# A change to a kernel

A Trainium2 kernel in raw Bass. Each change is traced through the code before it is run; then its result is given, and at the end why.

## The inputs

From the reference program:

~~~python
kernel_name = 'mk_adj_resnorm_d1_adj_r2_350559'
_drawn_inputs = setup_inputs
def setup_inputs(seed: int=0):
    np.random.seed(seed)
    _w = jnp.asarray
    def _rec_inputs():
        import jax
        import jax.numpy as jnp
        _gk = jax.random.key(seed)
        x = -0.006082 + 1.001 * jax.random.normal(jax.random.fold_in(_gk, 1), (32, 256, 64), jnp.float32)
        _a = jax.random.bernoulli(jax.random.fold_in(_gk, 2), 0.0078125, (32, 256, 256))
        _a = jnp.logical_or(_a, jnp.swapaxes(_a, -1, -2))
        _a = jnp.logical_or(_a, jnp.eye(256, dtype=bool))
        _af = _a.astype(jnp.float32)
        _af = _af * jax.random.uniform(jax.random.fold_in(_gk, 3), (32, 256, 256), jnp.float32, 0.05, 4.42607)
        adj = _af
        return (x, adj)
    x, adj = _rec_inputs()
    def _L0_gnn_setup():
        import jax, jax.numpy as jnp
        import numpy as np
        key = jax.random.key(seed)
        ks = jax.random.split(key, 6)
        B, N, F, H, O = (2, 256, 64, 192, 64)
        x = jax.random.normal(ks[0], (B, N, F), dtype=jnp.float32)
        adj = jax.random.normal(ks[1], (B, N, N), dtype=jnp.float32)
        W1 = jax.random.normal(ks[2], (2 * F, H), dtype=jnp.float32) * (1.0 / np.sqrt(2 * F))
        b1 = jax.random.normal(ks[3], (H,), dtype=jnp.float32) * 0.02
        W2 = jax.random.normal(ks[4], (H, O), dtype=jnp.float32) * (1.0 / np.sqrt(H))
        b2 = jax.random.normal(ks[5], (O,), dtype=jnp.float32) * 0.02
        return {'x': x, 'adj': adj, 'W1': W1, 'b1': b1, 'W2': W2, 'b2': b2}
    _L0_gnn_all = _L0_gnn_setup()
    _L0_gnn_in = {k: v for k, v in _L0_gnn_all.items() if k in ('W1', 'b1', 'W2', 'b2')}
    del _L0_gnn_all
    return {'x': x, 'adj': adj, 'L0_gnn_W1': _L0_gnn_in['W1'], 'L0_gnn_b1': _L0_gnn_in['b1'], 'L0_gnn_W2': _L0_gnn_in['W2'], 'L0_gnn_b2': _L0_gnn_in['b2']}
def setup_inputs(seed=0):
    import zlib
    import numpy as np
    out = dict(_drawn_inputs(seed))
    spreads = {}
    factors = {'L0_gnn_b1': 3.735}
    for name, (base, spread) in spreads.items():
        noise = np.random.default_rng([zlib.crc32(name.encode()), seed]).standard_normal(out[name].shape)
        drawn = base * np.exp(spread * noise) if base else spread * noise
        out[name] = jnp.asarray(drawn.astype(out[name].dtype))
    for name, factor in factors.items():
        out[name] = (out[name] * factor).astype(out[name].dtype)
    return out
~~~

## The kernel

This version passes the check below. Parts that the changes do not touch are left out, as marked.

~~~python
from contextlib import ExitStack
from itertools import groupby
import numpy as np
import concourse.bass as bass
from concourse import mybir
ALU = mybir.AluOpType
ACT = mybir.ActivationFunctionType
F32 = mybir.dt.float32
BF16 = mybir.dt.bfloat16
F16 = mybir.dt.float16
I32 = mybir.dt.int32
AX = mybir.AxisListType
GRAPHS, N, F, H, O = 32, 256, 64, 192, 64
EPS = 1e-5
P = 128
NT = N // P
PAIRS = GRAPHS // 2
HT = H - P
TILES = 2 * NT
X_CHUNKS = 4
TOP = 15
KEY_CAP = 15
# ... lines 23 to 27 left out
OWN, OTHER = 2, 1
SMALL, NSMALL = 6, 6
CAPS = [118, 96, 72, 48, 28, 16, 10] + [SMALL] * NSMALL
BIG_SLOTS = len(CAPS) - NSMALL
PIECES = ([("own", j, P, 1) for j in range(OWN)] + [("other", 0, P, 1)] + [("rest", s, CAPS[s], 1) for s in range(BIG_SLOTS)]
          + [("small", BIG_SLOTS, SMALL, NSMALL)])
# ... lines 34 to 41 stand in the diff
CLAMPED = 1
assert all(UNITS["main"][i] == [i] for i in range(CLAMPED))
def whole(piece):
# ... lines 45 to 57 stand in the diff
        if whole(i):
            HOT_START[i] = HOT_COLS
            HOT_COLS += TILES * P
    for i in pieces:
        if not whole(i):
            HOT_START[i] = HOT_COLS
# ... lines 64 to 69 stand in the diff
    p = np.arange(P)[:, None]
    earlier = p < np.arange(P)[None, :]
    arrays = dict(
        half=(np.float16, dict(
            places=np.broadcast_to(np.arange(P)[None, :] - P, (P, P)),
# ... lines 75 to 100 left out
        at = 0
# ... lines 102 to 106 left out
WEIGHTS = dict(w1at=(0, P), w1am=(P, P), w1bt=(2 * P, P), w1bm=(3 * P, P), w1v=(4 * P, HT), b1=(4 * P + HT, 2),
# ... lines 108 to 111 left out
        both = np.zeros((2, P // 2, 2, a.shape[1]), np.float32)
# ... lines 113 to 122 left out
class Pair:
    def __init__(self, i, offset, general=False):
        base = PAIRS if general else 0
        self.n = 2 * i + (offset + base)
        self.half = i + (offset + base) // 2
        self.side = offset % 2
        self.data = 2 * i + offset
        self.general = general
        self.i, self.offset = i, offset
    def follows(self, k):
        return not isinstance(self.n, int) or self.n >= k
    def last(self):
        return self.general or isinstance(self.n, int) and self.n == PAIRS - 1
    def at(self, distance):
        return Pair(self.i, self.offset + distance, self.general)
def build(nc, x, x_pairs, xT, adj, weights, half, single, order, general_consts, out):
    with ExitStack() as ctx:
        def sb(name, shape, dt=F32):
            return ctx.enter_context(nc.sbuf_tensor(name, shape, dt))
        def banks(name, n=1):
            return ctx.enter_context(nc.psum_tensor(name, [P, 512 * n], F32))
        def sem(name):
            return ctx.enter_context(nc.semaphore(name))
        def both_sems(name):
            return [sem(f"{name}{s}") for s in range(2)]
        def both(name, shape, dt=F32):
            return [sb(f"{name}{s}", shape, dt) for s in range(2)]
# ... lines 150 to 154 left out
        places = const("places")
        ident16, before, small_marks = const("ident16"), const("before"), const("small_marks")
        first_beyond = const("first_beyond")
        ident = sb("ident", [P, P], BF16)
# ... lines 159 to 189 left out
        deg = both("deg", [P, TILES])
        above = sb("above", [P, TILES, LIMITS], BF16)
        given = sb("given", [P, TILES])
        excess16 = both("excess16", [P, TILES], BF16)
        beyond, over = sb("beyond", [P, PAIRS * TILES]), sb("over", [P, PAIRS * TILES])
        over_junk, over_sum = sb("over_junk", [1, PAIRS * TILES]), sb("over_sum", [1, 1])
# ... lines 196 to 203 stand in the diff
        hot = both("hot", [P, HOT_COLS], BF16)
        xb = both("xb", [P, TILES, F])
        db = both("db", [P, TILES, F])
        xs = sb("xs", [P, N])
        vh = both("vh", [P, TILES, H], F16)
        vl = both("vl", [P, TILES, H], F16)
        vf = sb("vf", [P, TILES, H])
        u_sb = both("u_sb", [P, GROUPS, P])
        taken = [sb(f"taken{i}", [P, TILES, P]) for i in range(CLAMPED)]
        sums = both("sums", [P, GROUPS, P])
        small, small_sum = sb("small", [P, GROUPS, SMALL, NSMALL]), sb("small_sum", [P, GROUPS, SMALL])
# ... lines 215 to 233 left out
        ring = [banks(f"ring{i}", 2) for i in range(BUFFERS)]
# ... lines 235 to 261 left out
        over_ready = sem("over_ready")
# ... lines 263 to 269 stand in the diff
        slots_copied = sem("slots_copied")
        excess_ready = sem("excess_ready")
        db_ready, xb_ready = sem("db_ready"), sem("xb_ready")
        xs_ready, xs_copied = sem("xs_ready"), sem("xs_copied")
        u_ready = {"main": sem("u_main_ready"), "tail": sem("u_tail_ready")}
        u_copied = {"main": sem("u_main_copied"), "tail": sem("u_tail_copied")}
# ... lines 276 to 278 left out
        hot_ready = sem("hot_ready")
# ... lines 280 to 286 stand in the diff
        y_ready, y_copied = sem("y_ready"), sem("y_copied")
# ... lines 288 to 295 left out
        over_all = sem("over_all")
# ... lines 297 to 321 stand in the diff
        def run(eng, body, last=14):
# ... lines 323 to 332 left out
        def general_loop(eng, needed, body, after=None):
# ... lines 334 to 342 left out
        def _(eng):
# ... lines 344 to 351 left out
            def load_x(pair):
                if not pair.general and pair.follows(2):
                    eng.wait_ge(xb_ready, pair.n - 1)
                    eng.wait_ge(xs_ready, pair.n - 1)
# ... lines 356 to 598 left out
        def _(eng):
            eng.wait_ge(consts_ready, 1)
            eng.activation(idle_act[:, :], ones32[:, 0:1], ACT.Sqrt)
            def sum_chunk(c):
                eng.wait_ge(x_all_loaded[c], 16)
# ... lines 604 to 609 stand in the diff
                    eng.wait_ge(slots_ready, 2 * (pair.n - 1) + g + 1)
                eng.copy(maskT[:, g * NT:g * NT + NT, :].rearrange("p t r -> p (t r)"),
                         (bx1, bx2)[g][:, :]).then_inc(maskT_copied, 1)
            def copy_slots(pair, g):
                if not pair.general and pair.follows(1):
                    eng.wait_ge(hot_ready, NPIECES * pair.n)
# ... lines 616 to 618 left out
            def copy_xs(pair):
                eng.wait_ge(xs_ready, pair.n + 1)
# ... lines 621 to 623 left out
                eng.copy(xs[:, :], bx2[:, 0:N]).then_inc(xs_copied, 1)
            def copy_u_main(pair):
# ... lines 626 to 630 left out
                for g, b in enumerate((bx0, bx2)):
                    last = eng.activation(u_sb[pair.side][:, NT + g * NT:2 * NT + g * NT, :].rearrange("p c r -> p (c r)"),
                                          b[:, 0:N], ACT.Identity, bias=b1s[scaled(pair)][:, 0:1])
                last.then_inc(u_copied["main"], 1)
            def copy_u_tail(pair):
# ... lines 636 to 640 left out
                eng.activation(u_sb[pair.side][:, 0:NT, :].rearrange("p t r -> p (t r)"), bx1[:, 0:N], ACT.Identity,
                               bias=b1s[scaled(pair)][:, 1:2]).then_inc(u_copied["tail"], 1)
            def high_v(pair, g):
                eng.wait_ge(v_ready, 2 * pair.n + g + 1)
                if not pair.general and pair.follows(2):
                    eng.wait_ge(gathered["main"], NU["main"] * (pair.n - 1))
                    eng.wait_ge(gathered["tail"], NU["tail"] * (pair.n - 1))
# ... lines 648 to 661 left out
            def copy_y(pair):
# ... lines 663 to 665 left out
                eng.copy(y_sb[:, :, :].rearrange("p t o -> p (t o)"), bx3[:, 0:TILES * O]).then_inc(y_copied, 1)
            def seed(pair, part, unit):
                eng.wait_ge(u_copied[part], pair.n + 1)
# ... lines 669 to 675 stand in the diff
                n = PART[part].stop - PART[part].start
                pieces = UNITS[part][unit]
                if any(map(whole, pieces)):
                    to = columns(pair, part, unit)[0]
# ... lines 680 to 708 stand in the diff
                    eng.wait_ge(rstd_ready, pair.n)
# ... lines 710 to 719 left out
            def body(pair, has=always):
                elder, old, new = pair.at(-3), pair.at(-1), pair.at(1)
                if has(0):
                    high_v(pair, 1)
                if has(-1):
                    seed(old, "main", 5)
                if has(0):
                    full_v(pair, 1)
# ... lines 728 to 745 stand in the diff
                    copy_slots(new, 0)
                if has(0):
                    take_out(pair, 0)
                if has(1):
                    copy_xs(new)
# ... lines 751 to 764 left out
                if has(-1):
                    copy_y(old)
                if has(1):
                    full_v(new, 0)
                    high_v(new, 0)
# ... lines 770 to 775 stand in the diff
            copy_slots(Pair(0, 0), 1)
# ... lines 777 to 783 left out
            high_v(Pair(0, 0), 1)
# ... lines 785 to 790 stand in the diff
            copy_slots(Pair(0, 1), 0)
# ... lines 792 to 807 left out
            seed(Pair(0, 13), "main", 5)
# ... lines 809 to 821 stand in the diff
            copy_xs(Pair(0, 15))
# ... lines 823 to 834 left out
            seed(Pair(0, 14), "main", 4)
# ... lines 836 to 847 stand in the diff
            seed(Pair(0, 15), "main", 1)
# ... lines 849 to 851 left out
            seed(Pair(0, 15), "main", 3)
# ... lines 853 to 869 stand in the diff
                    copy_slots(pair, g)
# ... lines 871 to 881 left out
        def _(eng):
# ... lines 883 to 903 left out
            def keys(pair):
# ... lines 905 to 910 left out
                for name, at in (("from_here", 2), ("both_sides", 1), ("less_earlier", 0)):
                    last = eng.matmul(bx0[:, 0:TILES * (KEY_CAP + 1)], const(name),
                                      reaches[:, :, at:at + KEY_CAP + 1], start=(at == 2), stop=(at == 0))
                last.then_inc(keys_ready, 1)
            def turn_masks(pair, g):
                eng.wait_ge(perm_ready, pair.n + 1)
# ... lines 917 to 922 left out
                for k in range(NT):
# ... lines 924 to 930 stand in the diff
                if g == 0:
                    eng.wait_ge(ranks_ready, pair.n + 1)
# ... lines 933 to 935 left out
                for t in range(NT):
                    c = g * NT + t
                    for k in range(NT):
                        at = k * N + t * P
                        last = eng.matmul(b[:, at:at + P], before[:, :],
# ... lines 941 to 951 stand in the diff
                        eng.matmul(bx2[g * F:g * F + F, t * P:t * P + P], x_sb[pair.side][:, g * NT + t, :],
                                   perm[pair.side][:, g * NT + t, :], start=True, stop=True, skip_group_check=True)
            def excess_tail(pair):
                eng.wait_ge(excess16_ready, pair.n + 1)
                for t in range(NT):
# ... lines 957 to 963 stand in the diff
                eng.wait_ge(perm_ready, pair.n + 1)
# ... lines 965 to 967 left out
                elif pair.follows(2):
                    eng.wait_ge(z_added, pair.n - 1)
                elif pair.follows(1):
# ... lines 971 to 977 stand in the diff
                    eng.wait_ge(scales_ready[scaled(pair)], 2)
                eng.wait_ge(xs_copied, pair.n + 1)
                eng.wait_ge(slots_copied, 2 * pair.n + 1)
                for g, b in enumerate((bx0, bx2)):
                    rows = slice(g * F, g * F + F)
                    last = eng.matmul(b[:, 0:N], w1abs[scaled(pair)][rows, P:2 * P], xs[rows, :], start=True, stop=True)
                last.then_inc(u_ready["main"], 1)
# ... lines 985 to 990 left out
            def hidden_v(pair):
# ... lines 992 to 994 left out
                eng.wait_ge(u_copied["main"], pair.n + 1)
                eng.wait_ge(u_copied["tail"], pair.n + 1)
                for t in range(NT):
                    for g, b in enumerate((bx0, bx1)):
                        rows = slice(g * F, g * F + F)
                        last = eng.matmul(b[:, t * H:t * H + H], xT_sb[pair.side][rows, t * P:t * P + P],
                                          w1vs[scaled(pair)][rows, :], start=True, stop=True)
                        if t == NT - 1:
                            last.then_inc(v_ready, 1)
            def turn_perm(pair):
                eng.wait_ge(sums_started, pair.n + 1)
                if not pair.follows(1):
# ... lines 1007 to 1013 stand in the diff
                    if pair.general:
# ... lines 1015 to 1021 left out
                    eng.wait_ge(permT_copied, pair.n + (1 if pair.last() else 2))
                for step in range(first, end):
                    t, g = divmod(step, 3)
                    to = bx3[:, t * 2 * O:(t + 1) * 2 * O]
# ... lines 1026 to 1028 left out
                    else:
                        last = eng.matmul(to, sums[pair.side][:, t, :], w2ts[scaled(pair)][:, :, :].rearrange("p g o -> p (g o)"),
                                          start=False, stop=True, skip_group_check=True)
                if end == 3 * NT:
                    last.then_inc(y_ready, 1)
            def unsort_y(pair, first=0, end=TILES):
# ... lines 1035 to 1037 left out
                for c in range(first, end):
                    g, t = divmod(c, NT)
                    last = eng.matmul(bx3[:, (TILES + c) * O:(TILES + c + 1) * O], permT[pair.side][:, c, :],
                                      y_sb[:, t * 2 + g, :], start=True, stop=True)
                if end == TILES:
                    last.then_inc(z_ready, 1)
            def gather(pair, part, unit, first=0, end=TILES):
                pieces = UNITS[part][unit]
# ... lines 1046 to 1053 stand in the diff
                    c = g * NT + k
                    values = v[side][:, c, 0:P] if part == "main" else v[side][:, c, P:H]
                    return eng.matmul(to if part == "main" else to[g * HT:g * HT + HT], values, selection,
# ... lines 1057 to 1061 left out
                slots = [i for i in pieces if whole(i)]
                if slots:
                    kind, start = PIECES[slots[0]][0], HOT_START[slots[0]]
                    every = hot[side][:, start:start + len(slots) * TILES * P].rearrange(
                        "p (s c r) -> p s c r", s=len(slots), c=TILES)
                    for g, k, v in steps:
                        t = k if kind == "own" else 1 - k
                        group = t if part == "tail" else g * NT + t
                        last = put(wholes[:, :, group, :], g, k, v, every[:, :, g * NT + k, :], v is vh, v is vl)
# ... lines 1071 to 1076 stand in the diff
                        "p (c t w) -> p c t w", c=TILES, t=NT)[:, :, :, off:off + w]
                    for g, k, v in steps:
                        groups = slice(0, NT) if part == "tail" else slice(g * NT, g * NT + NT)
                        last = put(rests[:, groups, :], g, k, v, every[:, g * NT + k, :, :], k == 0 and v is vh,
                                   k == NT - 1 and v is vl)
                if end == TILES:
                    last.then_inc(gathered[part], 1)
# ... lines 1084 to 1272 left out
        def _(eng):
# ... lines 1274 to 1319 left out
            def ranks(pair):
                eng.wait_ge(keys_ready, pair.n + 1)
                if pair.follows(1):
                    eng.wait_ge(ranks_ready, pair.n)
                eng.tensor_tensor(steps_ahead[:, :, :], bx0[:, 0:TILES * (KEY_CAP + 1)].rearrange("p (c l) -> p c l", c=TILES),
                                  reaches[:, :, 1:KEY_CAP + 2], ALU.mult).then_inc(steps_ready, 1)
                eng.wait_ge(steps_ready, pair.n + 1)
                if pair.follows(1):
                    eng.wait_ge(perm_ready, pair.n)
                    if not pair.general:
                        eng.wait_ge(above_ready, pair.n)
                eng.tensor_reduce(rank[:, :], steps_ahead[:, :, :], AX.X, ALU.add).then_inc(ranks_ready, 1)
            def permutation(pair):
                eng.wait_ge(ranks_ready, pair.n + 1)
# ... lines 1334 to 1340 stand in the diff
                if pair.follows(1):
                    eng.wait_ge(given_ready, pair.n)
                eng.tensor_tensor(above[:, :, :], rank[:, :].unsqueeze(2).broadcast_to([P, TILES, LIMITS]),
                                  const("rank_limits").unsqueeze(1).broadcast_to([P, TILES, LIMITS]),
                                  ALU.is_lt).then_inc(above_ready, 1)
            def count_given(pair):
# ... lines 1347 to 1349 left out
                eng.tensor_reduce(given[:, :], above[:, :, :], AX.X, ALU.add).then_inc(given_ready, 1)
            def make_ident():
                eng.wait_ge(consts_loaded["half"], 16)
                eng.tensor_copy(ident[:, :], const("ident16")).then_inc(consts_ready, 1)
# ... lines 1354 to 1357 left out
            def weight_top():
                eng.wait_ge(w_sums_ready, 1)
                eng.tensor_reduce(w_top[:, :], w_sums, AX.X, ALU.max).then_inc(w_top_ready, 1)
            def most():
                eng.wait_ge(chunk_ready, X_CHUNKS)
                eng.tensor_reduce(x_most[:, :], x_sum[:, :], AX.X, ALU.max).then_inc(x_most_ready, 1)
# ... lines 1364 to 1396 left out
            def start_sums(pair):
# ... lines 1398 to 1404 left out
                if pair.general:
# ... lines 1406 to 1408 left out
                    eng.memset(sums[side][:, :, :], 0.0).then_inc(sums_started, 1)
# ... lines 1410 to 1413 left out
            def select(pair, piece):
                kind, s, n, number = PIECES[piece]
                if piece == 0:
                    eng.wait_ge(slots_copied, 2 * (pair.n + 1))
                    if pair.follows(2):
                        eng.wait_ge(gathered["main"], NU["main"] * (pair.n - 1))
                        eng.wait_ge(gathered["tail"], NU["tail"] * (pair.n - 1))
                start = HOT_START[piece]
                if whole(piece):
                    to = hot[pair.side][:, start:start + TILES * P].rearrange("p (g t r) -> p g t r", g=2, t=NT)
                    slots = slotT[:, :, :].rearrange("p (g k) (t r) -> p g (k t) r", g=2, t=NT)
                    if kind == "own":
                        eng.tensor_scalar(to, slots[:, :, 0::NT + 1, :], float(MARK - OWN + s), None,
                                          ALU.is_equal).then_inc(hot_ready, 1)
                    else:
                        eng.tensor_tensor(to, slots[:, :, 1:1 + NT, :],
                                          first_beyond.unsqueeze(1).unsqueeze(1).broadcast_to([P, 2, NT, P]),
                                          ALU.is_equal).then_inc(hot_ready, 1)
                    return
                unit, off = tail_unit(piece)
                w = width(UNITS["tail"][unit])
                to = hot[pair.side][:, start:start + TILES * NT * w].rearrange("p (c t w) -> p c t w", c=TILES, t=NT)
                if kind == "rest":
                    slots = slotT[:, :, :].rearrange("p c (t r) -> p c t r", r=P)[:, :, :, 0:n]
                    eng.tensor_scalar(to[:, :, :, off:off + n], slots, float(MARK + s), None,
                                      ALU.is_equal).then_inc(hot_ready, 1)
                else:
                    slots = slotT[:, :, :].rearrange("p c (t r) -> p (c t) r", r=P)[:, :, 0:n]
                    to = to.rearrange("p c t w -> p (c t) w")[:, :, off:off + number * n]
                    eng.tensor_tensor(
# ... lines 1444 to 1446 left out
                        .broadcast_to([P, TILES * NT, n, number]),
                        ALU.is_equal).then_inc(hot_ready, 1)
            def add(pair, part, piece):
                unit = next(u for u, pieces in enumerate(UNITS[part]) if piece in pieces)
                if piece == UNITS[part][unit][0]:
# ... lines 1452 to 1470 stand in the diff
                                  ALU.add).then_inc(reduced, 1)
# ... lines 1472 to 1479 stand in the diff
                eng.wait_ge(xb_ready, pair.n + 1)
# ... lines 1481 to 1507 left out
            def last_scale():
# ... lines 1509 to 1512 left out
                eng.tensor_tensor(o_sb[(PAIRS - 1) % 2][:, :, :], last_centred[:, :, :],
                                  rstd[:, :].unsqueeze(2).broadcast_to([P, TILES, O]), ALU.mult).then_inc(normed, 1)
            def body(pair, has=always):
# ... lines 1516 to 1546 left out
                if has(1):
                    ranks(new)
                if has(0):
                    select(pair, 8)
                if has(1):
# ... lines 1552 to 1563 stand in the diff
                    add(old, "tail", 5)
                if has(0):
                    select(pair, 9)
                if has(-1):
                    add(old, "tail", 6)
                if has(0):
# ... lines 1570 to 1588 stand in the diff
                    select(new, 0)
                if has(-1):
                    add_small(old)
                if has(1):
                    select(new, 1)
# ... lines 1594 to 1654 left out
            add_residual(Pair(0, 12))
# ... lines 1656 to 1677 stand in the diff
            add(Pair(0, 14), "tail", 0)
# ... lines 1679 to 1689 left out
            add(Pair(0, 14), "main", 3)
# ... lines 1691 to 1713 stand in the diff
            add(Pair(0, 15), "tail", 1)
# ... lines 1715 to 1719 left out
            add(Pair(0, 15), "tail", 3)
# ... lines 1721 to 1738 stand in the diff
            inverse_deviation(Pair(0, 14))
# ... lines 1740 to 1746 left out
            def general(pair):
# ... lines 1748 to 1759 left out
                with eng.Fori(0, N) as s:
# ... lines 1761 to 1769 left out
                    eng.tensor_tensor(tmp, ring[0][:, 1024 - GROUPS * P:1024], uf, ALU.add).then_inc(general_step, 1)
# ... lines 1771 to 1803 left out
~~~

## The check

Each version is built for the chip and then run in the instruction-level simulator with its race detector on. The run must end, and the outputs must be finite and agree with the reference within bounds. A version can fail by a data race, a semaphore race, a deadlock, NaN or inf, wrong values, a read of memory that it has not written, or a refusal by the build. The simulator fills memory that was never written with NaN and refuses most reads of bytes that still belong to an earlier tile. The race detector takes semaphore waits and drains, with what follows from them, as order. Queue order serves between TensorE's matmuls and transposes, except in the row-tile case below; on another engine it does not order a compute instruction's write after an earlier compute instruction's read, whatever the distance. It also counts as data races, when nothing orders them, two engines on one PSUM bank and 32-partition quadrant, reads included; two matmuls from different row tiles of one tiling mode into one bank and quadrant; and two Pool instructions in which different Q7 cores both read or both write the same 16 partitions, the cores being counted from each operand's start partition. A wait on an engine's compute instruction covers its earlier compute instructions. Most reads of SBUF or PSUM bytes last written under another tensor's name are refused, padding included.

## Change 1, to the kernel above

~~~diff
--- before.py
+++ after.py
@@ -34,8 +34,10 @@
 NPIECES, SMALL_PIECE = len(PIECES), len(PIECES) - 1
 GROUPS = NT + TILES
 PART = {"tail": slice(0, NT), "main": slice(NT, GROUPS)}
-UNITS = {"tail": [[0, 1], [2, 3], [4, 5, 6], [7, 8, 9, 10]], "main": [[0], [1], [2], [3], [4], [5, 6], [7, 8, 9, 10]]}
+UNITS = {"tail": [[0, 1], [2, 3], [4, 7, 5, 6], [8, 9, 10]], "main": [[0], [1], [2], [3], [4, 7], [5, 6], [8, 9, 10]]}
 NU = {part: len(UNITS[part]) for part in PART}
+JOINT = {part: NU[part] - 1 for part in PART}
+RING_UNITS = {"tail": NU["tail"] - 1, "main": NU["main"]}
 LIMITS = len(CAPS) + OWN + OTHER
 assert len(CAPS) <= KEY_CAP
 BUFFERS = 2
@@ -45,13 +47,18 @@
     return PIECES[piece][0] in ("own", "other")
 def width(pieces):
     return sum(PIECES[i][2] * PIECES[i][3] for i in pieces if not whole(i))
+def before_in(unit, piece):
+    return unit[:unit.index(piece)]
 def added_in(part, unit):
-    return [i for i in UNITS[part][unit] if i != SMALL_PIECE and not (part == "main" and i < CLAMPED)]
-ADDS_BEFORE = {part: [sum(len(added_in(part, u)) for u in range(n)) for n in range(NU[part] + 1)] for part in PART}
-ADDS = {part: ADDS_BEFORE[part][NU[part]] for part in PART}
+    return [i for i in UNITS[part][unit] if not (part == "main" and i < CLAMPED)]
+ADD_ORDER = {part: [i for u in range(JOINT[part]) for i in added_in(part, u)] for part in PART}
+ADDS_BEFORE = {part: [sum(len(added_in(part, u)) for u in range(n)) for n in range(JOINT[part] + 1)] for part in PART}
+ADDS = {part: len(ADD_ORDER[part]) for part in PART}
+JOINT_ADDS = [i for i in UNITS["main"][JOINT["main"]] if i != SMALL_PIECE]
+assert UNITS["main"][JOINT["main"]] == UNITS["tail"][JOINT["tail"]]
 def tail_unit(piece):
     unit = next(u for u, pieces in enumerate(UNITS["tail"]) if piece in pieces)
-    return unit, width(i for i in UNITS["tail"][unit] if i < piece)
+    return unit, width(before_in(UNITS["tail"][unit], piece))
 HOT_START, HOT_COLS = {}, 0
 for pieces in UNITS["tail"]:
     for i in pieces:
@@ -64,6 +71,7 @@
     HOT_COLS += TILES * NT * width(pieces)
 assert all(NT * (P * sum(map(whole, pieces)) + width(pieces)) <= 512 for pieces in UNITS["tail"])
 assert all(TILES * (P * sum(map(whole, pieces)) + width(pieces)) <= 512 for pieces in UNITS["main"])
+assert GROUPS * width(UNITS["main"][JOINT["main"]]) <= 512
 GENERAL_STEPS = 3
 CONSTS = {}
 def constants():
@@ -196,8 +204,8 @@
         over_int = sb("over_int", [1, 1], I32)
         reaches = sb("reaches", [P, TILES, LEVELS], BF16)
         steps_ahead = sb("steps_ahead", [P, TILES, KEY_CAP + 1])
-        rank = sb("rank", [P, TILES])
-        perm = both("perm", [P, TILES, P])
+        rank = sb("rank", [P, TILES], F16)
+        perm16, perm = both("perm16", [P, TILES, P], BF16), both("perm", [P, TILES, P])
         permT = both("permT", [P, TILES, P])
         maskT = sb("maskT", [P, TILES, N], BF16)
         slotT = sb("slotT", [P, TILES, N], F16)
@@ -263,7 +271,7 @@
         over_added, over_summed = sem("over_added"), sem("over_summed")
         keys_ready, steps_ready = sem("keys_ready"), sem("steps_ready")
         ranks_ready = sem("ranks_ready")
-        perm_ready = sem("perm_ready")
+        perm_ready, perm_widened = sem("perm_ready"), sem("perm_widened")
         maskT_ready = sem("maskT_ready")
         maskT_copied = sem("maskT_copied")
         slots_ready = sem("slots_ready")
@@ -280,7 +288,7 @@
         seeded = {"main": sem("main_seeded"), "tail": sem("tail_seeded")}
         gathered = {"main": sem("main_gathered"), "tail": sem("tail_gathered")}
         added = {"main": sem("main_added"), "tail": sem("tail_added")}
-        clamped = {"main": sem("main_clamped"), "tail": sem("tail_clamped")}
+        joint_added, clamped = sem("joint_added"), sem("clamped")
         reduced, summed = sem("reduced"), sem("summed")
         taken_out, taken_added = sem("taken_out"), sem("taken_added")
         permT_ready, permT_copied = sem("permT_ready"), sem("permT_copied")
@@ -297,25 +305,35 @@
         general_saved = sem("general_saved")
         general_hot, general_gathered = sem("general_hot"), sem("general_gathered")
         general_step = sem("general_step")
-        def perm16(side, c):
-            return perm[side][:, c, :].bitcast(BF16).rearrange("p (r two) -> p r two", two=2)[:, :, 1]
         def bank(pair, part, unit):
-            b = ring[(pair.n * NU[part] + unit if isinstance(pair.n, int) else pair.side * NU[part] + unit) % BUFFERS]
+            turn = pair.n if isinstance(pair.n, int) else pair.side
+            b = ring[(turn * RING_UNITS[part] + unit) % BUFFERS]
             return b[:, 0:512] if part == "tail" else b[:, 512:1024]
         def columns(pair, part, unit):
+            if unit == JOINT[part]:
+                w = width(UNITS[part][unit])
+                b = bank(pair, "main", JOINT["main"])[:, 0:GROUPS * w].rearrange("p (c w) -> p c w", c=GROUPS)
+                return None, b[:, PART[part], :]
             n, b = PART[part].stop - PART[part].start, bank(pair, part, unit)
             slots, w = sum(map(whole, UNITS[part][unit])), width(UNITS[part][unit])
             at = slots * n * P
             return (b[:, 0:at].rearrange("p (s c r) -> p s c r", s=slots, c=n) if slots else None,
                     b[:, at:at + n * w].rearrange("p (c w) -> p c w", c=n) if w else None)
+        def within(unit_pieces, columns_of, piece):
+            _, _, cap, slots = PIECES[piece]
+            off = width(before_in(unit_pieces, piece))
+            v = columns_of[:, :, off:off + slots * cap]
+            return v if slots == 1 else v.rearrange("p c (r s) -> p c r s", r=cap)
         def view(pair, part, unit, piece):
-            _, _, cap, slots = PIECES[piece]
             wholes, rests = columns(pair, part, unit)
             if whole(piece):
                 return wholes[:, UNITS[part][unit].index(piece), :, :]
-            off = width(i for i in UNITS[part][unit] if i < piece)
-            v = rests[:, :, off:off + slots * cap]
-            return v if slots == 1 else v.rearrange("p c (r s) -> p c r s", r=cap)
+            return within(UNITS[part][unit], rests, piece)
+        def joint_view(pair, piece):
+            unit = UNITS["main"][JOINT["main"]]
+            w = width(unit)
+            b = bank(pair, "main", JOINT["main"])[:, 0:GROUPS * w].rearrange("p (c w) -> p c w", c=GROUPS)
+            return within(unit, b, piece)
         block = ctx.enter_context(nc.Block())
         def always(distance):
             return True
@@ -604,6 +622,12 @@
                 if c:
                     eng.wait_ge(chunk_ready, c)
                 eng.activation(x_abs[:, :], x_all[:, c, :], ACT.Abs, accum_out=x_sum[:, c:c + 1]).then_inc(chunk_ready, 1)
+            def widen_perm(pair):
+                eng.wait_ge(perm_ready, pair.n + 1)
+                if pair.follows(2):
+                    eng.wait_ge(xs_ready, pair.n - 1)
+                eng.copy(perm[pair.side][:, :, :].rearrange("p c r -> p (c r)"),
+                         perm16[pair.side][:, :, :].rearrange("p c r -> p (c r)")).then_inc(perm_widened, 1)
             def copy_maskT(pair, g):
                 eng.wait_ge(maskT_ready, 2 * pair.n + g + 1)
                 if pair.follows(1):
@@ -669,7 +693,7 @@
                 if unit >= BUFFERS:
                     released(pair, part, unit - BUFFERS)
                 elif pair.follows(1):
-                    released(pair.at(-1), part, unit + NU[part] - BUFFERS)
+                    released(pair.at(-1), part, unit + RING_UNITS[part] - BUFFERS)
                 else:
                     eng.wait_ge(banks_set, 2 * (unit + 1))
                 u = u_sb[pair.side][:, PART[part], :]
@@ -680,29 +704,37 @@
                     last = eng.copy(to, u.unsqueeze(1).broadcast_to([P, sum(map(whole, pieces)), n, P]))
                 for piece in pieces:
                     if not whole(piece):
-                        _, _, cap, slots = PIECES[piece]
-                        v = u[:, :, 0:cap]
-                        last = eng.copy(view(pair, part, unit, piece),
-                                        v if slots == 1 else v.unsqueeze(3).broadcast_to([P, n, cap, slots]))
+                        last = eng.copy(view(pair, part, unit, piece), u[:, :, 0:PIECES[piece][2]])
                 last.then_inc(seeded[part], 1)
+            def seed_joint(pair):
+                eng.wait_ge(u_copied["main"], pair.n + 1)
+                eng.wait_ge(u_copied["tail"], pair.n + 1)
+                released(pair, "main", JOINT["main"] - BUFFERS)
+                for piece in UNITS["main"][JOINT["main"]]:
+                    _, _, cap, slots = PIECES[piece]
+                    v = u_sb[pair.side][:, :, 0:cap]
+                    last = eng.copy(joint_view(pair, piece),
+                                    v if slots == 1 else v.unsqueeze(3).broadcast_to([P, GROUPS, cap, slots]))
+                last.then_inc(seeded["main"], 1)
             def released(pair, part, unit):
                 if part == "main" and unit < CLAMPED:
                     eng.wait_ge(taken_out, CLAMPED * pair.n + unit + 1)
-                    return
-                eng.wait_ge(added[part], ADDS[part] * pair.n + ADDS_BEFORE[part][unit + 1])
-                if SMALL_PIECE in UNITS[part][unit]:
-                    eng.wait_ge(clamped[part], pair.n + 1)
+                elif part == "main" and unit == JOINT["main"]:
+                    eng.wait_ge(joint_added, len(JOINT_ADDS) * (pair.n + 1))
+                    eng.wait_ge(clamped, pair.n + 1)
+                else:
+                    eng.wait_ge(added[part], ADDS[part] * pair.n + ADDS_BEFORE[part][unit + 1])
             def take_out(pair, piece):
                 eng.wait_ge(gathered["main"], NU["main"] * pair.n + piece + 1)
                 if pair.follows(1):
                     eng.wait_ge(taken_added, CLAMPED * (pair.n - 1) + piece + 1)
                 eng.activation(taken[piece][:, :, :], view(pair, "main", piece, piece), ACT.Relu).then_inc(taken_out, 1)
-            def clamp_small(pair, part):
-                eng.wait_ge(gathered[part], NU[part] * (pair.n + 1))
+            def clamp_small(pair):
+                for part in PART:
+                    eng.wait_ge(gathered[part], NU[part] * (pair.n + 1))
                 if pair.follows(1):
                     eng.wait_ge(reduced, pair.n)
-                eng.activation(small[:, PART[part], :, :], view(pair, part, NU[part] - 1, SMALL_PIECE),
-                               ACT.Relu).then_inc(clamped[part], 1)
+                eng.activation(small[:, :, :, :], joint_view(pair, SMALL_PIECE), ACT.Relu).then_inc(clamped, 1)
             def deviation(pair):
                 eng.wait_ge(total_ready, pair.n + 1)
                 if pair.follows(1):
@@ -728,18 +760,16 @@
                 if has(-3):
                     deviation(elder)
                 if has(-1):
-                    seed(old, "tail", 3)
-                    seed(old, "main", 6)
-                if has(1):
+                    seed_joint(old)
+                if has(1):
+                    widen_perm(new)
                     copy_maskT(new, 0)
-                if has(-1):
-                    clamp_small(old, "tail")
                 if has(1):
                     copy_maskT(new, 1)
                 if has(0):
                     seed(pair, "main", 0)
                 if has(-1):
-                    clamp_small(old, "main")
+                    clamp_small(old)
                 if has(0):
                     seed(pair, "tail", 0)
                 if has(1):
@@ -770,6 +800,7 @@
                 if has(0):
                     seed(pair, "main", 4)
             eng.wait_ge(consts_loaded["single"], 16)
+            widen_perm(Pair(0, 0))
             copy_maskT(Pair(0, 0), 0)
             copy_maskT(Pair(0, 0), 1)
             copy_slots(Pair(0, 0), 0)
@@ -785,6 +816,7 @@
             sum_chunk(2)
             full_v(Pair(0, 0), 1)
             sum_chunk(3)
+            widen_perm(Pair(0, 1))
             copy_maskT(Pair(0, 1), 0)
             copy_maskT(Pair(0, 1), 1)
             seed(Pair(0, 0), "tail", 0)
@@ -809,13 +841,12 @@
             full_v(Pair(0, 14), 1)
             deviation(Pair(0, 11))
             high_v(Pair(0, 14), 1)
-            seed(Pair(0, 13), "tail", 3)
-            seed(Pair(0, 13), "main", 6)
+            seed_joint(Pair(0, 13))
+            widen_perm(Pair(0, 15))
             copy_maskT(Pair(0, 15), 0)
-            clamp_small(Pair(0, 13), "tail")
             seed(Pair(0, 14), "main", 0)
             copy_maskT(Pair(0, 15), 1)
-            clamp_small(Pair(0, 13), "main")
+            clamp_small(Pair(0, 13))
             copy_slots(Pair(0, 15), 0)
             seed(Pair(0, 14), "tail", 0)
             copy_slots(Pair(0, 15), 1)
@@ -836,12 +867,10 @@
             high_v(Pair(0, 15), 0)
             seed(Pair(0, 14), "main", 5)
             deviation(Pair(0, 12))
-            seed(Pair(0, 14), "tail", 3)
             high_v(Pair(0, 15), 1)
-            seed(Pair(0, 14), "main", 6)
-            clamp_small(Pair(0, 14), "tail")
+            seed_joint(Pair(0, 14))
             seed(Pair(0, 15), "main", 0)
-            clamp_small(Pair(0, 14), "main")
+            clamp_small(Pair(0, 14))
             seed(Pair(0, 15), "tail", 0)
             seed(Pair(0, 15), "tail", 1)
             take_out(Pair(0, 15), 0)
@@ -853,17 +882,16 @@
             seed(Pair(0, 15), "main", 4)
             deviation(Pair(0, 13))
             copy_y(Pair(0, 14))
-            seed(Pair(0, 15), "tail", 3)
             seed(Pair(0, 15), "main", 5)
-            seed(Pair(0, 15), "main", 6)
-            clamp_small(Pair(0, 15), "tail")
-            clamp_small(Pair(0, 15), "main")
+            seed_joint(Pair(0, 15))
+            clamp_small(Pair(0, 15))
             copy_y(Pair(0, 15))
             sum_over()
             deviation(Pair(0, 14))
             last_deviation()
             needed = general_needed(eng)
             def general(pair):
+                widen_perm(pair)
                 for g in range(2):
                     copy_maskT(pair, g)
                 for g in range(2):
@@ -924,7 +952,7 @@
                     for t in range(NT):
                         at = k * N + t * P
                         last = eng.matmul((bx1, bx2)[g][:, at:at + P], mask[pair.side][:, g * NT + t, k * P:k * P + P],
-                                          perm16(pair.side, g * NT + t), start=True, stop=True)
+                                          perm16[pair.side][:, g * NT + t, :], start=True, stop=True)
                 last.then_inc(maskT_ready, 1)
             def number_slots(pair, g):
                 b = (bx0, bx1)[g]
@@ -941,11 +969,11 @@
                                           maskT[:, g * NT + k, t * P:t * P + P], start=True, stop=(k == t))
                         if k != t:
                             last = eng.matmul(b[:, at:at + P], least[pair.side][:, g, t * (NT + 1):t * (NT + 1) + 1].to_broadcast([P, P]),
-                                              perm16(pair.side, c), start=False, stop=True)
+                                              perm16[pair.side][:, c, :], start=False, stop=True)
                 last.then_inc(slots_ready, 1)
             def sort_x(pair):
                 eng.wait_ge(x_loaded[pair.side], 16 * (pair.half + 1))
-                eng.wait_ge(perm_ready, pair.n + 1)
+                eng.wait_ge(perm_widened, pair.n + 1)
                 eng.wait_ge(maskT_copied, 2 * pair.n + 2)
                 for t in range(NT):
                     for g in range(2):
@@ -957,7 +985,7 @@
                     for g in range(2):
                         c = g * NT + t
                         last = eng.matmul(bx2[g * HT:g * HT + HT, N + t * P:N + t * P + P],
-                                          excess16[pair.side][:, c:c + 1].to_broadcast([P, HT]), perm16(pair.side, c),
+                                          excess16[pair.side][:, c:c + 1].to_broadcast([P, HT]), perm16[pair.side][:, c, :],
                                           start=True, stop=True, skip_group_check=True)
                 last.then_inc(xs_ready, 1)
             def excess_main(pair):
@@ -971,7 +999,7 @@
                     eng.wait_ge(permT_copied, pair.n)
                 for c in range(TILES):
                     last = eng.matmul(bx3[:, c * P:c * P + P], excess16[pair.side][:, c:c + 1].to_broadcast([P, P]),
-                                      perm16(pair.side, c), start=True, stop=True)
+                                      perm16[pair.side][:, c, :], start=True, stop=True)
                 last.then_inc(excess_ready, 1)
             def hidden_u_main(pair):
                 if first_scaled(pair):
@@ -1007,7 +1035,7 @@
                     eng.wait_ge(consts_ready, 3)
                 to = bx3.bitcast(BF16)
                 for c in range(TILES):
-                    last = eng.transpose(to[:, c * P:c * P + P], perm16(pair.side, c), ident[:, :])
+                    last = eng.transpose(to[:, c * P:c * P + P], perm16[pair.side][:, c, :], ident[:, :])
                 last.then_inc(permT_ready, 1)
             def project(pair, first=0, end=3 * NT):
                 if first == 0:
@@ -1046,8 +1074,11 @@
                 if first == 0:
                     if unit == 0:
                         eng.wait_ge(vl_ready, 2 * (pair.n + 1))
-                    eng.wait_ge(hot_ready, NPIECES * pair.n + pieces[-1] + 1)
-                    eng.wait_ge(seeded[part], NU[part] * pair.n + unit + 1)
+                    eng.wait_ge(hot_ready, NPIECES * pair.n + max(pieces) + 1)
+                    if unit == JOINT[part]:
+                        eng.wait_ge(seeded["main"], NU["main"] * (pair.n + 1))
+                    else:
+                        eng.wait_ge(seeded[part], RING_UNITS[part] * pair.n + unit + 1)
                 side = pair.side
                 wholes, rests = columns(pair, part, unit)
                 def put(to, g, k, v, selection, first, final):
@@ -1071,6 +1102,7 @@
                 slots = [i for i in pieces if not whole(i)]
                 if slots:
                     w, (of, off) = width(slots), tail_unit(slots[0])
+                    assert UNITS["tail"][of][UNITS["tail"][of].index(slots[0]):][:len(slots)] == slots
                     full = width(UNITS["tail"][of])
                     start = HOT_START[slots[0]]
                     every = hot[side][:, start:start + TILES * NT * full].rearrange(
@@ -1334,7 +1366,7 @@
                 if pair.follows(2):
                     eng.wait_ge(permT_ready, pair.n - 1)
                     eng.wait_ge(xs_ready, pair.n - 1)
-                eng.tensor_tensor(perm[pair.side][:, :, :], places.unsqueeze(1).broadcast_to([P, TILES, P]),
+                eng.tensor_tensor(perm16[pair.side][:, :, :], places.unsqueeze(1).broadcast_to([P, TILES, P]),
                                   rank[:, :].unsqueeze(2).broadcast_to([P, TILES, P]), ALU.is_equal).then_inc(perm_ready, 1)
             def ranks_above(pair):
                 eng.wait_ge(ranks_ready, pair.n + 1)
@@ -1452,19 +1484,28 @@
                     eng.wait_ge(gathered[part], NU[part] * pair.n + unit + 1)
                     if piece == 0:
                         eng.wait_ge(sums_started, pair.n + 1)
-                    if SMALL_PIECE in UNITS[part][unit]:
-                        eng.wait_ge(clamped[part], pair.n + 1)
                 to = sums[pair.side][:, PART[part], 0:PIECES[piece][2]]
-                nth = piece - (CLAMPED if part == "main" else 0)
+                nth = ADD_ORDER[part].index(piece)
                 if nth:
                     eng.wait_ge(added[part], ADDS[part] * pair.n + nth)
                 elif part == "main":
                     eng.wait_ge(taken_added, CLAMPED * (pair.n + 1))
                 eng.scalar_tensor_tensor(out=to, in0=view(pair, part, unit, piece), scalar=0.0, in1=to,
                                          op0=ALU.max, op1=ALU.add).then_inc(added[part], 1)
+            def add_joint(pair, piece):
+                nth = JOINT_ADDS.index(piece)
+                if nth:
+                    eng.wait_ge(joint_added, len(JOINT_ADDS) * pair.n + nth)
+                else:
+                    for part in PART:
+                        eng.wait_ge(gathered[part], NU[part] * (pair.n + 1))
+                        eng.wait_ge(added[part], ADDS[part] * (pair.n + 1))
+                    eng.wait_ge(clamped, pair.n + 1)
+                to = sums[pair.side][:, :, 0:PIECES[piece][2]]
+                eng.scalar_tensor_tensor(out=to, in0=joint_view(pair, piece), scalar=0.0, in1=to,
+                                         op0=ALU.max, op1=ALU.add).then_inc(joint_added, 1)
             def reduce_small(pair):
-                eng.wait_ge(clamped["main"], pair.n + 1)
-                eng.wait_ge(clamped["tail"], pair.n + 1)
+                eng.wait_ge(clamped, pair.n + 1)
                 if pair.follows(1):
                     eng.wait_ge(summed, pair.n)
                 eng.tensor_reduce(small_sum[:, :, :], small[:, :, :, :], AX.X,
@@ -1472,8 +1513,7 @@
             def add_small(pair):
                 to = sums[pair.side][:, :, 0:SMALL]
                 eng.wait_ge(reduced, pair.n + 1)
-                eng.wait_ge(added["main"], ADDS["main"] * (pair.n + 1))
-                eng.wait_ge(added["tail"], ADDS["tail"] * (pair.n + 1))
+                eng.wait_ge(joint_added, len(JOINT_ADDS) * (pair.n + 1))
                 eng.tensor_tensor(to, to, small_sum[:, :, :], ALU.add).then_inc(summed, 1)
             def add_residual(pair):
                 eng.wait_ge(z_ready, pair.n + 1)
@@ -1552,12 +1592,14 @@
                     permutation(new)
                 if has(-1):
                     add(old, "main", 4)
+                    add(old, "main", 7)
                 if has(0):
                     start_sums(pair)
                 if has(-1):
                     add(old, "main", 5)
                     add(old, "main", 6)
                     add(old, "tail", 4)
+                    add(old, "tail", 7)
                 if has(1):
                     ranks_above(new)
                 if has(-1):
@@ -1570,19 +1612,14 @@
                     select(pair, 10)
                 if has(1):
                     count_given(new)
-                if has(-1):
-                    add(old, "tail", 7)
                 if has(-3):
                     inverse_deviation(elder)
                 if has(2):
                     count_masks(second)
                 if has(-1):
-                    add(old, "tail", 8)
-                    add(old, "main", 7)
-                    add(old, "tail", 9)
-                    add(old, "main", 8)
+                    add_joint(old, 8)
                     reduce_small(old)
-                    add(old, "main", 9)
+                    add_joint(old, 9)
                 if has(0):
                     add(pair, "tail", 0)
                 if has(1):
@@ -1656,22 +1693,20 @@
             ranks(Pair(0, 15))
             permutation(Pair(0, 15))
             add(Pair(0, 13), "main", 4)
+            add(Pair(0, 13), "main", 7)
             start_sums(Pair(0, 14))
             add(Pair(0, 13), "main", 5)
             add(Pair(0, 13), "main", 6)
             add(Pair(0, 13), "tail", 4)
+            add(Pair(0, 13), "tail", 7)
             add(Pair(0, 13), "tail", 5)
             select(Pair(0, 14), 9)
             ranks_above(Pair(0, 15))
             select(Pair(0, 14), 10)
             count_given(Pair(0, 15))
             add(Pair(0, 13), "tail", 6)
-            add(Pair(0, 13), "main", 7)
-            add(Pair(0, 13), "main", 8)
-            add(Pair(0, 13), "tail", 7)
-            add(Pair(0, 13), "tail", 8)
-            add(Pair(0, 13), "tail", 9)
-            add(Pair(0, 13), "main", 9)
+            add_joint(Pair(0, 13), 8)
+            add_joint(Pair(0, 13), 9)
             select(Pair(0, 15), 0)
             select(Pair(0, 15), 1)
             inverse_deviation(Pair(0, 11))
@@ -1691,23 +1726,21 @@
             add_residual(Pair(0, 13))
             add(Pair(0, 14), "tail", 3)
             add(Pair(0, 14), "main", 4)
+            add(Pair(0, 14), "main", 7)
             start_sums(Pair(0, 15))
             add(Pair(0, 14), "main", 5)
             inverse_deviation(Pair(0, 12))
             add(Pair(0, 14), "main", 6)
             add(Pair(0, 14), "tail", 4)
+            add(Pair(0, 14), "tail", 7)
             add(Pair(0, 14), "tail", 5)
             add(Pair(0, 14), "tail", 6)
-            add(Pair(0, 14), "tail", 7)
-            add(Pair(0, 14), "tail", 8)
-            add(Pair(0, 14), "main", 7)
-            add(Pair(0, 14), "tail", 9)
             select(Pair(0, 15), 6)
-            add(Pair(0, 14), "main", 8)
+            add_joint(Pair(0, 14), 8)
             select(Pair(0, 15), 7)
             select(Pair(0, 15), 8)
             reduce_small(Pair(0, 14))
-            add(Pair(0, 14), "main", 9)
+            add_joint(Pair(0, 14), 9)
             add(Pair(0, 15), "tail", 0)
             add_small(Pair(0, 14))
             statistics(Pair(0, 13))
@@ -1721,18 +1754,16 @@
             add(Pair(0, 15), "main", 3)
             inverse_deviation(Pair(0, 13))
             add(Pair(0, 15), "main", 4)
+            add(Pair(0, 15), "main", 7)
             add(Pair(0, 15), "tail", 4)
+            add(Pair(0, 15), "tail", 7)
             add(Pair(0, 15), "tail", 5)
             add(Pair(0, 15), "tail", 6)
-            add(Pair(0, 15), "tail", 7)
             add(Pair(0, 15), "main", 5)
             add(Pair(0, 15), "main", 6)
-            add(Pair(0, 15), "tail", 8)
-            add(Pair(0, 15), "main", 7)
             reduce_small(Pair(0, 15))
-            add(Pair(0, 15), "main", 8)
-            add(Pair(0, 15), "tail", 9)
-            add(Pair(0, 15), "main", 9)
+            add_joint(Pair(0, 15), 8)
+            add_joint(Pair(0, 15), 9)
             add_residual(Pair(0, 14))
             add_small(Pair(0, 15))
             statistics(Pair(0, 14))
~~~

### Trace

1. The hunks, in order.
 - UNITS moves piece 7 next to piece 4, and pieces 8, 9, 10 become one unit shared by both parts. JOINT, RING_UNITS, ADD_ORDER and JOINT_ADDS are new.
 - `tail_unit` takes offsets from list order. A new assert bounds the joint width.
 - `rank` becomes F16. `perm16` (BF16) is new, and `perm` stays F32.
 - Semaphores `perm_widened` and `joint_added` are new, and `clamped` becomes one semaphore.
 - `bank`, `columns`, `view`, `within` and `joint_view` are reworked.
 - ScalarE gains `widen_perm` and `seed_joint`, one `clamp_small` replaces two, and `released` changes.
 - TensorE reads `perm16` as a tensor, `sort_x` waits on `perm_widened`, and `gather` has new waits.
 - VectorE writes `perm16`, gains `add_joint`, and reorders its adds.

2. Sizes. Pieces 3 to 9 have widths 118, 96, 72, 48, 28, 16, 10, and piece 10 has 36.
 - Tail unit 2 is 96+28+72+48 = 244, times 2 = 488. Main [4,7] is 124·4 = 496, and main [5,6] is 480.
 - Joint is 62·6 = 372. All are within 512.
 - The hot columns of the partial pieces were 118+216+90 = 424 and are now 118+244+62 = 424, so `hot` keeps its size.
 - `perm16` adds 2·4·128·2 = 2048 bytes per partition; `rank` shrinks.

3. Do `select` and `gather` agree on offsets?
 - `tail_unit` gives 4→0, 7→96, 5→124, 6→196 in unit 2, and 8→0, 9→16, 10→26 in unit 3.
 - Main [4,7] reads off 0, w 124. Main [5,6] reads off 124, w 120. The contiguity assert holds for both.
 - The wait `max(pieces) + 1` is 8 for [4,7,5,6] and [4,7], so piece 7's selection is included. The offsets agree.

4. Seed counts. `seed` runs for tail units 0–2 (three per pair) and main 0–5, and `seed_joint` makes main's seventh.
 - Pair 0: the tail waits are 1, 2, 3, main's are 1..6, and the joint gathers wait for 7.
 - Pair 15: tail waits 46..48, main 106..111, joint 112.
 - ScalarE issues `seed(old, "main", 5)` before `seed_joint(old)`, and that before `seed(pair, "main", 0)`. The threshold 7(n+1) therefore cannot be met by the next pair's seeds.

5. Ring turns. Tail uses (3n+unit)%2.
 - Pair 1 unit 0 takes ring 1, last held by pair 0 unit 1. `released(prev, tail, 0+3-2)` names exactly unit 1.
 - Unit 1 names unit 2, with ADDS_BEFORE["tail"] = [0,2,4,8], so index 3 exists.
 - Main uses (7n+unit)%2: unit 0 waits for old unit 5 (ADDS_BEFORE[6] = 7). Unit 1 waits for the joint unit through `joint_added` 2(n+1) and `clamped`.
 - `seed_joint` waits for unit 4, which ends at 5 adds (1, 2, 3, 4, 7).
 - In the loop, `side` has the parity of n, and both strides are odd, so the register form names the same bank.

6. The shared bank. Could ScalarE, VectorE and TensorE meet there?
 - Both gathers follow `seed_joint` through `seeded["main"]`.
 - `clamp_small` waits for `gathered[part]` at NU·(n+1) in both parts. `add_joint(…, 8)` waits for `clamped` and both gathered counts. The next seed into that bank waits for `joint_added` and `clamped`.
 - Tail gathers write halves of the partitions and main gathers all 128 partitions. Both contract over all 128 rows, so row tiles do not differ.
 - The seeds need `has_written` bits left set. The Trainium skill's PSUM page says engine writes do not alter the bits. The start flag in `put` is left out, but the preserved seeds rest on the same flag. Every pair of engines is ordered.

7. Add order on VectorE. The body gives main 4, 7, 5, 6 and tail 4, 7, 5, 6, matching ADD_ORDER (main 1,2,3,4,7,5,6; tail 0,1,2,3,4,7,5,6).
 - Pairs 13, 14 and 15 are spelled out: 13 and 14 match. Pair 15 puts tail 4, 7, 5, 6 before main 5, 6, each list still in order.
 - `add_joint(…, 8)` waits for 7(n+1) main and 8(n+1) tail adds. The 9 follows 8 by `joint_added`, and `add_small` waits for 2(n+1). The read-modify-writes of `sums` are chained.

8. Can `seed_joint` or `clamp_small` stall?
 - In the body, ScalarE's `seed_joint(old)` needs main 4 and 7. VectorE issues those after `permutation(new)` and before `start_sums`.
 - `widen_perm(new)` needs `perm_ready`, also issued there. `seed(pair, "main", 0)` needs main 5 and 6, whose gather needs the seed at the body's top.
 - `clamp_small(old)` then precedes VectorE's `add_joint(old, 8)`.
 - Pair 14 has `select(Pair(0, 15), 7)` after `add_joint(Pair(0, 14), 8)`. Only pair 15's units holding piece 7 or later need it.
 - TensorE's call order is left out. No cycle appears in the printed queues.

9. `perm16` and `perm`. VectorE writes all of `perm16` under its own name. `widen_perm` waits for `perm_ready` n+1, and fills `perm`, which `sort_x` reads after `perm_widened`.
 - Reuse of `perm` waits for `xs_ready` n−1, incremented by `excess_tail`. Matmuls complete in order by the skill, so an earlier `sort_x` is covered.
 - Reuse of `perm16` must follow ScalarE's read two pairs before. `permutation` waits for `xs_ready` n−1, which follows `sort_x`, which waited for `perm_widened`. That read is ordered too.
 - `widen_perm` accompanies `copy_maskT` for pairs 0, 1, the loop, 15 and the general pairs.

10. `rank` as F16: values that can match `places` are small integers from −128 to −1, exact in F16, and the DVE computes in FP32 internally.
 - The remaining question is `eng.tensor_reduce(rank[:, :], steps_ahead[:, :, :], AX.X, ALU.add)`: a sum now written to a 16-bit tile. The check names a builder refusal for low-precision accumulation.
 - No permission stands in the printed head of `build`, and other printed add reductions (`given`) go to F32. Whether a permission surrounds the build is in lines left out. The Trainium skill does not say when such a check fires. This remains a risk rather than a demonstrated failure.

11. `small` is filled in one activation over six groups. The operand is p, c, r, s, the same rank as before, and `reduced` n guards reuse. The single `clamped` then serves `reduce_small`.

12. Weighing. The riskiest new access is the joint bank, closed by `clamp_small` waiting on both `gathered` counts and `add_joint` waiting on `clamped`. The counts, offsets and reuse orders close. The one live doubt is the F16 sum into `rank` at build, and it is not settled by a printed line. The forecast is that the version passes, with a build refusal as the main alternative.

Verdict before the run: it passes the check (chance of passing: 66 in 100).

### Result

The version was refused by the build.

~~~text
ValueError: Not accumulating in float32! This might be a precision bug. Fix or silence `with nc.allow_low_precision(reason=...):`
  line 1832, in kernel: build(nc, *args, out)
  line 1304, in build: @block.vector
  line 1636, in _: ranks(Pair(0, 0))
  line 1363, in ranks: eng.tensor_reduce(rank[:, :], steps_ahead[:, :, :], AX.X, ALU.add).then_inc(ranks_ready, 1)
~~~

## Trying a fix

Step 10 found it: the message stops at line 1363, the add reduction into `rank`, which the change made F16. The repair chosen here gives that sum an F32 output; silencing would loosen a check. The printed add reductions `given` and `small_sum` already use F32.

~~~diff
--- before.py
+++ after.py
@@ -205,5 +205,5 @@
         reaches = sb("reaches", [P, TILES, LEVELS], BF16)
         steps_ahead = sb("steps_ahead", [P, TILES, KEY_CAP + 1])
-        rank = sb("rank", [P, TILES], F16)
+        rank = sb("rank", [P, TILES])
         perm16, perm = both("perm16", [P, TILES, P], BF16), both("perm", [P, TILES, P])
         permT = both("permT", [P, TILES, P])
~~~

An F32 `rank` satisfies the accumulation check, and its two printed readers, `permutation` and `ranks_above`, took an F32 `rank` before the change. The tile grows by only 8 bytes of data per partition. `perm16` stays BF16 and the joint unit stays. The refusal came in the first `ranks` call, so a later race or deadlock could still have been hidden, chiefly in TensorE's left-out call order. Chance of passing: 80 in 100.

The patched version passed the check.

The run confirms that an F32 `rank` satisfies the build, and the check found no race, deadlock or wrong value in the patched version; it was not run on a chip. The message also offers `nc.allow_low_precision`, so an F32 output was a choice and not the only way past this refusal. The patch cures the fault and gives up only the F16 `rank`. Summing into an F32 tile and copying it to an F16 one would keep that part, which no run tested.

## Why change 1 failed

The deciding rule comes from the message: the builder checks the output dtype of an add reduction when the instruction is traced, and a 16-bit output is refused unless a permission covers the call. The instruction itself did not change. Before the change, `rank` took the default `F32`, and that kept this call clear of the check.

On a chip. The build refuses this version, so no program exists and nothing reaches a chip.

The trace in hindsight. Step 10 reached the exact line and quoted it, and named the refusal, but called it a risk, and step 12 forecast a pass with a build refusal as the main alternative. Step 10 left open a permission that might stand in lines left out, although the printed code pointed the other way. `rank` had been float32, so this call had needed no permission, the diff adds none beside it, and the body of `ranks` is printed in full with none inside.

Step 10 also says that the check names a builder refusal for low-precision accumulation, and that is false: the check as printed lists only "a refusal by the build" and gives no grounds for one. The exactness in F16 that step 10 states first has no bearing on the refusal, because the builder's objection goes by dtype and not by value.

The patched version keeps the other lines of the change as they are, so the closings of steps 2 to 9 and 11 agree with a passing simulator run.

To carry over. When a change narrows a tile's dtype, find every instruction that writes the tile. An add reduction into a 16-bit output is refused by this builder unless `nc.allow_low_precision` covers that call, even where the sums are exact in that dtype; a float32 output keeps the sum clear of the check.
